# Moving the threshold search's lower-bound vector and the router's scaled logits from SBUF into spare columns of the `ps_m` PSUM banks

A Trainium2 kernel in raw Bass, reviewed for correctness before it was run.

## The reference

~~~python
import numpy as np
import jax
import jax.numpy as jnp
def _softmax(x, axis=-1):
    return jax.nn.softmax(x, axis=axis)
def _gelu(x):
    return jax.nn.gelu(x, approximate=True)
def _silu(x):
    return jax.nn.silu(x)
def _sigmoid(x):
    return jax.nn.sigmoid(x)
def _layernorm(x, axis=-1, eps=1e-05):
    m = jnp.mean(x, axis=axis, keepdims=True)
    v = jnp.var(x, axis=axis, keepdims=True)
    return (x - m) / jnp.sqrt(v + eps)
def _scatter_add(tgt, idx, src, axis=0):
    return tgt.at[idx].add(src)
def _segment_sum(src, seg, n):
    return jax.ops.segment_sum(src, seg, n)
kernel_name = 'mk_xattn_ffn_d1_seqx_r4_51acaf'
def setup_inputs(seed: int=0):
    np.random.seed(seed)
    _w = jnp.asarray
    def _rec_inputs():
        import jax
        import jax.numpy as jnp
        _rk = jax.random.key(seed)
        x = -0.0002928 + 1 * jax.random.normal(jax.random.fold_in(_rk, 1), (8, 512, 256), jnp.float32)
        _lenS = 512 - jax.random.randint(jax.random.fold_in(_rk, 7), (8,), 0, max(1, 512 // 4) + 1, jnp.int32)
        _lenS2 = 64 - jax.random.randint(jax.random.fold_in(_rk, 8), (8,), 0, max(1, 64 // 4) + 1, jnp.int32)
        _ctx_1024P = jax.random.normal(jax.random.fold_in(_rk, 11), (8, 16, 256), jnp.float32)
        _ctx_1024c = jax.random.dirichlet(jax.random.fold_in(_rk, 511), 0.3 * jnp.ones((16,), jnp.float32), (8, 64))
        _ctx_1024t = jnp.einsum('bsk,bkd->bsd', _ctx_1024c, _ctx_1024P)
        _ctx_1024t = _ctx_1024t * jax.lax.rsqrt(jnp.mean(jnp.square(_ctx_1024t)) + 1e-12) * 0.953939
        ctx_1024 = -1.39393e-06 + 0.999914 * (_ctx_1024t + 0.3 * jax.random.normal(jax.random.fold_in(_rk, 611), (8, 64, 256), jnp.float32))
        _validS = jnp.arange(512)[None, :] < _lenS[:, None]
        _validS2 = jnp.arange(64)[None, :] < _lenS2[:, None]
        _causal = jnp.tril(jnp.ones((512, 512), dtype=bool))
        mask_BxSxS2_ff1 = jnp.where(jnp.ones((8, 512, 64), dtype=bool), 1.0, 0.0).astype(jnp.float32)
        return (x, ctx_1024, mask_BxSxS2_ff1)
    x, ctx_1024, mask_BxSxS2_ff1 = _rec_inputs()
    def _L0_xattn_setup():
        import jax, jax.numpy as jnp
        import numpy as np
        B, S, D, H = (2, 512, 256, 16)
        DK = D // H
        key = jax.random.key(seed)
        ks = jax.random.split(key, 12)
        sc = 1.0 / np.sqrt(D)
        return {'target': jax.random.normal(ks[0], (B, S, D), jnp.float32), 'source': jax.random.normal(ks[1], (B, S, D), jnp.float32), 'memory': jax.random.normal(ks[2], (B, S, D), jnp.float32), 'mask': jnp.ones((B, S, S), jnp.float32), 'WQ': jax.random.normal(ks[3], (D, D), jnp.float32) * sc, 'bQ': jnp.zeros((D,), jnp.float32), 'WK': jax.random.normal(ks[4], (D, D), jnp.float32) * sc, 'bK': jnp.zeros((D,), jnp.float32), 'WV': jax.random.normal(ks[5], (D, D), jnp.float32) * sc, 'bV': jnp.zeros((D,), jnp.float32), 'Wp': jax.random.normal(ks[6], (D, D), jnp.float32) * sc, 'bp': jnp.zeros((D,), jnp.float32)}
    _L0_xattn_all = _L0_xattn_setup()
    _L0_xattn_in = {k: v for k, v in _L0_xattn_all.items() if k in ('WQ', 'bQ', 'WK', 'bK', 'WV', 'bV', 'Wp', 'bp')}
    del _L0_xattn_all
    def _L0_ffn_setup():
        import jax, jax.numpy as jnp
        import numpy as np
        NUM_EXPERTS = 8
        HIDDEN = 256
        D_FF = 1024
        SCALE = 0.8
        SPARSITY = 0.1
        def _perturb_attractive(w, scale=SCALE, sparsity=SPARSITY):
            a = jnp.abs(w)
            flat = a.ravel()
            n = flat.shape[0]
            k = max(1, int(n * sparsity / 2))
            s = jnp.sort(flat)
            thr_bot = s[k - 1]
            thr_top = s[n - k]
            tier = jnp.where(a >= thr_top, -1.0, jnp.where(a <= thr_bot, 1.0, 0.0))
            return w + scale * w * tier
        def _stack_expert_params(w):
            pw = _perturb_attractive(w)
            return jnp.concatenate([w[None], jnp.broadcast_to(pw, (NUM_EXPERTS - 1,) + w.shape)], axis=0)
        key = jax.random.key(seed)
        ks = jax.random.split(key, 6)
        B, S, H, F, E = (2, 512, HIDDEN, D_FF, NUM_EXPERTS)
        return {'x': jax.random.normal(ks[0], (B, S, H), dtype=jnp.float32), 'W1': jax.random.normal(ks[1], (H, F), dtype=jnp.float32) * (1.0 / np.sqrt(H)), 'b1': jax.random.normal(ks[2], (F,), dtype=jnp.float32) * 0.02, 'W2': jax.random.normal(ks[3], (F, H), dtype=jnp.float32) * (1.0 / np.sqrt(F)), 'b2': jax.random.normal(ks[4], (H,), dtype=jnp.float32) * 0.02, 'ln_gamma': jnp.ones((H,), dtype=jnp.float32), 'ln_beta': jnp.zeros((H,), dtype=jnp.float32), 'Wr': jax.random.normal(ks[5], (H, E), dtype=jnp.float32) * (1.0 / np.sqrt(H)), 'br': jnp.zeros((E,), dtype=jnp.float32)}
    _L0_ffn_all = _L0_ffn_setup()
    _L0_ffn_in = {k: v for k, v in _L0_ffn_all.items() if k in ('W1', 'b1', 'W2', 'b2', 'ln_gamma', 'ln_beta', 'Wr', 'br')}
    del _L0_ffn_all
    return {'x': x, 'ctx_1024': ctx_1024, 'mask_BxSxS2_ff1': mask_BxSxS2_ff1, 'L0_xattn_WQ': _L0_xattn_in['WQ'], 'L0_xattn_bQ': _L0_xattn_in['bQ'], 'L0_xattn_WK': _L0_xattn_in['WK'], 'L0_xattn_bK': _L0_xattn_in['bK'], 'L0_xattn_WV': _L0_xattn_in['WV'], 'L0_xattn_bV': _L0_xattn_in['bV'], 'L0_xattn_Wp': _L0_xattn_in['Wp'], 'L0_xattn_bp': _L0_xattn_in['bp'], 'L0_ffn_W1': _L0_ffn_in['W1'], 'L0_ffn_b1': _L0_ffn_in['b1'], 'L0_ffn_W2': _L0_ffn_in['W2'], 'L0_ffn_b2': _L0_ffn_in['b2'], 'L0_ffn_ln_gamma': _L0_ffn_in['ln_gamma'], 'L0_ffn_ln_beta': _L0_ffn_in['ln_beta'], 'L0_ffn_Wr': _L0_ffn_in['Wr'], 'L0_ffn_br': _L0_ffn_in['br']}
def reference(x, ctx_1024, mask_BxSxS2_ff1, L0_xattn_WQ, L0_xattn_bQ, L0_xattn_WK, L0_xattn_bK, L0_xattn_WV, L0_xattn_bV, L0_xattn_Wp, L0_xattn_bp, L0_ffn_W1, L0_ffn_b1, L0_ffn_W2, L0_ffn_b2, L0_ffn_ln_gamma, L0_ffn_ln_beta, L0_ffn_Wr, L0_ffn_br):
    import jax
    import jax.numpy as jnp
    def _L0_xattn_ref(target, source, memory, mask, WQ, bQ, WK, bK, WV, bV, Wp, bp):
        import jax, jax.numpy as jnp
        import numpy as np
        B, S, D, H = (2, 512, 256, 16)
        DK = D // H
        b = target.shape[0]
        Q = (target @ WQ + bQ).reshape(b, H, -1, DK)
        K = (source @ WK + bK).reshape(b, H, -1, DK)
        V = (memory @ WV + bV).reshape(b, H, -1, DK)
        scale = jnp.asarray(K.shape[-1], jnp.float32) ** 0.5
        QK_T = jnp.einsum('bhqd,bhkd->bhqk', Q, K)
        QK_T = QK_T * mask[:, None, :, :]
        attn = jax.nn.softmax(QK_T, axis=-1) / scale
        out = jnp.einsum('bhqk,bhkd->bhqd', attn, V)
        out = out.transpose(0, 2, 1, 3).reshape(b, -1, D)
        return out @ Wp + bp
    def _L0_ffn_ref(x, W1, b1, W2, b2, ln_gamma, ln_beta, Wr, br):
        import jax, jax.numpy as jnp
        import numpy as np
        NUM_EXPERTS = 8
        HIDDEN = 256
        D_FF = 1024
        SCALE = 0.8
        SPARSITY = 0.1
        def _perturb_attractive(w, scale=SCALE, sparsity=SPARSITY):
            a = jnp.abs(w)
            flat = a.ravel()
            n = flat.shape[0]
            k = max(1, int(n * sparsity / 2))
            s = jnp.sort(flat)
            thr_bot = s[k - 1]
            thr_top = s[n - k]
            tier = jnp.where(a >= thr_top, -1.0, jnp.where(a <= thr_bot, 1.0, 0.0))
            return w + scale * w * tier
        def _stack_expert_params(w):
            pw = _perturb_attractive(w)
            return jnp.concatenate([w[None], jnp.broadcast_to(pw, (NUM_EXPERTS - 1,) + w.shape)], axis=0)
        mu = jnp.mean(x, axis=-1, keepdims=True)
        var = jnp.mean(jnp.square(x - mu), axis=-1, keepdims=True)
        h = (x - mu) * jax.lax.rsqrt(var + 1e-05) * ln_gamma + ln_beta
        logits = jnp.einsum('bsh,he->bse', h, Wr) + br
        probs = jax.nn.softmax(logits, axis=-1)
        W1s = _stack_expert_params(W1)
        b1s = _stack_expert_params(b1)
        W2s = _stack_expert_params(W2)
        b2s = _stack_expert_params(b2)
        pre = jnp.einsum('bsh,ehf->besf', x, W1s) + b1s[None, :, None, :]
        act = jax.nn.gelu(pre)
        y = jnp.einsum('besf,efh->besh', act, W2s) + b2s[None, :, None, :]
        out = jnp.einsum('bse,besh->bsh', probs, y)
        return out
    x = x + _L0_xattn_ref(_layernorm(x, axis=-1), ctx_1024, ctx_1024, mask_BxSxS2_ff1, L0_xattn_WQ, L0_xattn_bQ, L0_xattn_WK, L0_xattn_bK, L0_xattn_WV, L0_xattn_bV, L0_xattn_Wp, L0_xattn_bp)
    x = x + _L0_ffn_ref(_layernorm(x, axis=-1), L0_ffn_W1, L0_ffn_b1, L0_ffn_W2, L0_ffn_b2, L0_ffn_ln_gamma, L0_ffn_ln_beta, L0_ffn_Wr, L0_ffn_br)
    return x
_drawn_inputs = setup_inputs
def setup_inputs(seed=0):
    import zlib
    import numpy as np
    out = dict(_drawn_inputs(seed))
    spreads = {'L0_xattn_bQ': (0.0, 0.1),
     'L0_xattn_bK': (0.0, 0.1),
     'L0_xattn_bV': (0.0, 0.442),
     'L0_xattn_bp': (0.0, 0.1),
     'L0_ffn_ln_gamma': (1.0, 0.6),
     'L0_ffn_ln_beta': (0.0, 0.8),
     'L0_ffn_br': (0.0, 0.8)}
    factors = {'L0_ffn_b1': 6.481, 'L0_ffn_b2': 3.768}
    for name, (base, spread) in spreads.items():
        noise = np.random.default_rng([zlib.crc32(name.encode()), seed]).standard_normal(out[name].shape)
        drawn = base * np.exp(spread * noise) if base else spread * noise
        out[name] = jnp.asarray(drawn.astype(out[name].dtype))
    for name, factor in factors.items():
        out[name] = (out[name] * factor).astype(out[name].dtype)
    return out
~~~

## The kernel before

This version passed the check below.

Parts that the change does not touch are left out, as marked.

~~~python
from contextlib import ExitStack
import concourse.bass as bass
from concourse import mybir
ALU = mybir.AluOpType
ACT = mybir.ActivationFunctionType
AX = mybir.AxisListType
F32 = mybir.dt.float32
F32R = mybir.dt.float32r
BF16 = mybir.dt.bfloat16
U16 = mybir.dt.uint16
U32 = mybir.dt.uint32
P = 128
EPS = 1e-5
SPARSITY = 0.1
SCALE = 0.8
BITS = (15, 16)
AHEAD = 3
class Signal:
    def __init__(self, handle, per):
        self.handle, self.per = handle, per
    def at(self, batch, count=None):
        return (batch + 1) * self.per + (self.per if count is None else count)
def build_program(nc, x, ctx_in, mask, WQ, bQ, WK, bK, WV, bV, Wp, bp,
                  W1, b1, W2, b2, gamma, beta, Wr, br, out):
    B, S, D = x.shape
    CT = ctx_in.shape[1]
    F = W1.shape[1]
    E = Wr.shape[1]
    H = 16
    DK = D // H
    NT = S // P
    DC = D // P
    FC = F // P
    HH = H // 2
    R = S // H
    C = S // R
    CC = C // NT
    G = H // 2
    VW = 2 * DK + 2
    KC = B * CT // P
# ... lines 41 to 44 left out
    SEARCH_N = [D * F, D * F, D * F, D * F, F, F, D, D]
    RANKS = [rank(n, s % 2 == 0) for s, n in enumerate(SEARCH_N)]
    NS = len(RANKS)
    WN = D * F // P
    ctx = ExitStack()
    def sb(name, shape, dt=F32):
        return ctx.enter_context(nc.sbuf_tensor(name, shape, dt))
    def sig(name, per=1):
        s = Signal(ctx.enter_context(nc.semaphore(name)), per)
        signals.append(s)
        return s
    def sem(name):
        return ctx.enter_context(nc.semaphore(name))
    signals = []
    ps_s, ps_l, ps_y, ps_m = (ctx.enter_context(nc.psum_tensor(f"ps_{n}", [P, 2, 512], F32)) for n in "slym")
    q_scr = nc.dram_tensor("q_scr", [2, B, H, DK, C, R], F32, kind="Internal").ap()
    v_scr = nc.dram_tensor("v_scr", [B, CT, D], F32, kind="Internal").ap()
    k_scr = nc.dram_tensor("k_scr", [B, CT, D], F32, kind="Internal").ap()
    kh_scr = nc.dram_tensor("kh_scr", [B, P, 2 * DC * CT], F32, kind="Internal").ap()
    xt_scr = nc.dram_tensor("xt_scr", [B, P, DC * S], F32, kind="Internal").ap()
    acc_scr = nc.dram_tensor("acc_scr", [B, P, NT * (D + 1)], F32, kind="Internal").ap()
# ... lines 66 to 80 left out
    kv = view(region_a, 4 * DC * D + KC * D, 2, KC, D)
    kk = view(region_a, 4 * DC * D + 3 * KC * D, KC, D)
    sc = view(region_a, 0, NT, H * CT)
    pT = view(region_a, 4 * H * CT, 2, G * P)
    wraw = view(region_b, 0, 2, WN)
    x2T = view(region_b, 0, DC, S)
    g = view(region_b, DC * S, 4, S)
    keep = view(region_b, DC * S + 4 * S, NT, D)
    wagain = view(region_a, 0, 2, WN)
    tier = view(region_a, 2 * WN, WN)
    cT = [view(r, 0, DC, B * CT) for r in region_c]
    kT = [view(r, DC * B * CT, DC, B * CT) for r in region_c]
    gs = [view(r, 0, 4, S) for r in region_c]
    wkv = [view(r, 0, 2, DC, D) for r in region_d]
    oT = [view(r, 0, DC, S) for r in region_d]
    ident = sb("ident", [P, P])
    ones = sb("ones", [P, P])
    ones_bf = sb("ones_bf", [P, 2], BF16)
    mhalf = sb("mhalf", [P, NT])
    epsb = sb("epsb", [P, NT])
    wqp = [sb(f"wqp_{n}", [P, 2, DC, D], F32R) for n in ("hi", "lo")]
    bq = sb("bq", [P, DC])
    rows = sb("rows", [P, 3, D])
    bkb, bvb, bpb = (rows[:, n, :] for n in range(3))
    w1s = [sb(f"w1_{n}", [P, DC * F], F32R) for n in ("hi", "lo")]
    w2s = [sb(f"w2_{n}", [P, FC * D], F32R) for n in ("hi", "lo")]
    bias = sb("bias", [P, 2, FC + DC])
    b2row = sb("b2row", [P, 2, D])
    gam = sb("gam", [P, DC])
    bet = sb("bet", [P, DC])
    wr = sb("wr", [P, DC, E])
    gw = sb("gw", [P, DC, E])
    bw = sb("bw", [P, DC, E])
    brb = sb("brb", [P, E])
    rc = sb("rc", [P, E])
    key = sb("key", [P, 4, WN], U16)
    skey = sb("skey", [P, 4, FC], U16)
    ind = [sb(f"ind{n}", [P, WN], BF16) for n in range(4)]
    sind = sb("sind", [P, 4, FC])
    sabs = sb("sabs", [P, FC + DC])
    ranks = sb("ranks", [P, NS])
    prefix = sb("prefix", [P, NS])
    cand = sb("cand", [P, NS])
    low = sb("low", [P, NS])
    half = sb("half", [P, 2])
    below = sb("below", [P, NS])
    cnt = sb("cnt", [P, NS])
    fail = sb("fail", [P, NS])
    fcnt = sb("fcnt", [P, NS])
    smark = sb("smark", [P, 4, FC], U16)
    thr = sb("thr", [P, NS, 2], U16)
    xa = sb("xa", [P, NT, D])
    x2 = sb("x2", [P, NT, D])
    mk = sb("mk", [P, NT, CT])
    stat = sb("stat", [P, NT, 6])
    mv = [sb(f"mv{n}", [P, NT, 2]) for n in range(2)]
    var = [sb(f"var{n}", [P, NT]) for n in range(2)]
    rstd = [sb(f"rstd{n}", [P, NT]) for n in range(2)]
    nmean = [sb(f"nmean{n}", [P, NT]) for n in range(2)]
    shiftby = [sb(f"shiftby{n}", [P, NT]) for n in range(2)]
    rvar = sb("rvar", [P, NT])
    rrstd = sb("rrstd", [P, NT])
    carry = sb("carry", [P, 1])
    tick = sb("tick", [P, 1])
    xh = [xa, sb("xh1", [P, NT, D])]
    xhT = [sb(f"xhT_{n}", [P, DC, S], F32R) for n in ("hi", "lo")]
    qn = [sb(f"qn_{n}", [P, DC, S], F32R) for n in ("hi", "lo")]
    qs = [sb(f"qs_{n}", [P, DC, S], F32R) for n in ("hi", "lo")]
    kbd = sb("kbd", [P, 2, DC, HH, CT], F32R)
    vbd = sb("vbd", [P, G, VW])
    mx = sb("mx", [P, NT, H])
    rs = sb("rs", [P, 2, H])
    on = sb("on", [P, NT, D])
    x2s = [sb(f"x2s_{n}", [P, DC, S], F32R) for n in ("hi", "lo")]
    lg = sb("lg", [P, NT, E])
    lt = sb("lt", [P, NT, E])
    lmx = sb("lmx", [P, NT])
    s8 = sb("s8", [P, NT])
    s7 = sb("s7", [P, NT])
    p0 = sb("p0", [P, NT])
    acc = sb("acc", [P, NT, D + 1])
    ld_w4 = [sem(f"ld_w{n}") for n in "qkvp"]
    ld_bq = sem("ld_bq")
    ld_route = sem("ld_route")
    ld_row = [sem(f"ld_row_{n}") for n in ("bk", "bv", "bp")]
    ld_ctx = sem("ld_ctx")
    ld_w = [sem(f"ld_w{n}") for n in "12"]
# ... lines 168 to 191 left out
    key_ready = sem("key_ready")
    state_ready = sem("state_ready")
    key_mark = sem("key_mark")
    thr_ready = sem("thr_ready")
# ... lines 196 to 206 left out
    below_step = sig("below_step")
    cand_step = sig("cand_step")
    low_step = sig("low_step")
    half_step = sig("half_step")
    x_in = sig("x_in", 16)
# ... lines 212 to 247 left out
    r_rstd = sig("r_rstd")
    r_step = sig("r_step", 4)
    r_exp = sig("r_exp")
    r_sum = sig("r_sum", 3)
# ... lines 252 to 265 left out
    def three(eng, out_ap, a, b, first=True, last=True):
        eng.matmul(out_ap, a[0], b[0], start=first, stop=False)
        eng.matmul(out_ap, a[0], b[1], start=False, stop=False)
        return eng.matmul(out_ap, a[1], b[0], start=False, stop=last)
    def wait(eng, signal, batch, count=None):
        value = signal.at(batch, count)
        if not (isinstance(value, int) and value <= 0):
# ... lines 273 to 278 left out
    TURN = (BITS[0] - AHEAD) // 4
# ... lines 280 to 294 left out
    def _(sp):
# ... lines 296 to 335 left out
        def load_row(n, v):
            sp.dma_start(rows[:, n, :], v.rearrange("(a d) -> a d", a=1).to_broadcast([P, D])).then_inc(ld_row[n], 16)
        with nc.allow_non_contiguous_dma(reason="small vectors laid out by partition"):
            sp.dma_start(ctxt[:], ctx_in.rearrange("b t d -> (b t) d").rearrange("(k p) d -> p k d", p=P)).then_inc(ld_ctx, 16)
# ... lines 340 to 352 left out
            load_w(3, Wp)
            sp.dma_start(b2row[:, 0, :], b2.rearrange("(a d) -> a d", a=1).to_broadcast([P, D])).then_inc(ld_b2row, 16)
            sp.dma_start(gam[:], gamma.rearrange("(c p) -> p c", p=P)).then_inc(ld_route, 16)
            sp.dma_start(bet[:], beta.rearrange("(c p) -> p c", p=P)).then_inc(ld_route, 16)
            sp.dma_start(wr[:], Wr.rearrange("(c p) e -> p c e", p=P)).then_inc(ld_route, 16)
            sp.dma_start(brb[:], br.rearrange("(a e) -> a e", a=1).to_broadcast([P, E])).then_inc(ld_route, 16)
        sp.wait_ge(kv_biased, KC)
        sp.dma_start(k_scr.rearrange("b t d -> (b t) d").rearrange("(k p) d -> p k d", p=P), kv[:, 0]).then_inc(kv_out, 16)
# ... lines 361 to 434 left out
    def _(pe):
# ... lines 436 to 441 left out
            for c in range(DC):
                for t in range(NT):
                    mm = pe.transpose(ps_s[:, c, t * P:(t + 1) * P], xh[0][:, t, c * P:(c + 1) * P], ident[:])
            mm.then_inc(xT_turned.handle, 1)
        def queries(b):
            wait(pe, xT_hi, b)
            wait(pe, xT_lo, b)
            if not isinstance(b, int) or b > 0:
                wait(pe, pT_ready, b - 1, 2)
            for m in range(DC):
                for c in range(DC):
                    mm = three(pe, ps_s[:, m, :], w_of(0, c, slice(m * P, (m + 1) * P)),
                               [t[:, c, :] for t in xhT], c == 0, c == DC - 1)
                mm.then_inc(q_product.handle, 1)
        def scores(b, j, m):
            if j == 0:
                wait(pe, q_in, b)
                wait(pe, k_in, b)
                wait(pe, x2_ready, b - 1, m + 1)
            elif (j, m) in ((1, 1), (2, 0)):
                wait(pe, x2T_ready, b - 1)
                wait(pe, s_masked, b, DC * (j - 1) + m + 1)
            else:
                wait(pe, s_masked, b, DC * (j - 1) + m + 1)
            three(pe, ps_s[:, m, :], [t[:, m, j * P:(j + 1) * P] for t in qs],
                  [kbd[:, n, m].rearrange("p h k -> p (h k)") for n in range(2)]).then_inc(s_product.handle, 1)
        def turn_probs(b, j, last=False):
            wait(pe, p_exp, b, j + 1)
            if j == 0:
                wait(pe, s_masked, b)
            elif j == 1 and not last:
                wait(pe, xT_lo, b + 1)
            elif j == 2 and not last:
                wait(pe, q_lo, b + 1)
            else:
                wait(pe, pT_ready, b, j)
            for n in range(G):
                mm = pe.transpose(ps_s[:, n // 4, (n % 4) * P:(n % 4 + 1) * P], sc[:, j, n * P:(n + 1) * P], ident[:])
            mm.then_inc(p_turned.handle, 1)
        def values(b, j):
            wait(pe, pT_ready, b, j + 1)
            if j == 0:
                wait(pe, v_in, b)
                wait(pe, r_step, b - 1, 1)
            else:
                wait(pe, o_norm, b, j)
            for n in range(G):
                mm = pe.matmul(ps_m[:, 0, n * VW:(n + 1) * VW], pT[:, j % 2, n * P:(n + 1) * P], vbd[:, n, :],
                               start=True, stop=True)
            mm.then_inc(o_product.handle, 1)
        def turn_output(b):
            wait(pe, o_norm, b)
            wait(pe, pT_ready, b)
            for c in range(DC):
                for t in range(NT):
                    mm = pe.transpose(ps_s[:, c, t * P:(t + 1) * P], on[:, t, c * P:(c + 1) * P], ident[:])
            mm.then_inc(o_turned.handle, 1)
        def project(b):
            wait(pe, oT_hi, b)
            wait(pe, oT_lo, b)
            for t in range(NT):
                for c in range(DC):
                    mm = three(pe, ps_s[:, t // 2, (t % 2) * D:(t % 2) * D + D],
                               [o[:, c, t * P:(t + 1) * P] for o in oT], w_of(1, c, slice(0, D)), c == 0, c == DC - 1)
                if t % 2:
                    mm.then_inc(a_product.handle, 1)
        def turn_x2(b):
            wait(pe, ln[1]["xhat"], b)
            wait(pe, x2_ready, b)
            if not isinstance(b, int) or b + 1 < B:
                wait(pe, s_masked, b + 1, 3)
            for c in range(DC):
                for t in range(NT):
                    mm = pe.transpose(ps_s[:, c, t * P:(t + 1) * P], xh[1][:, t, c * P:(c + 1) * P], ident[:])
            mm.then_inc(x2_turned.handle, 1)
        def router(b, t):
            if t == 0:
                wait(pe, x2T_ready, b)
            for c in range(DC):
                mm = pe.matmul(ps_m[:, 0, t * E:(t + 1) * E], x2T[:, c, t * P:(t + 1) * P], gw[:, c, :],
                               start=c == 0, stop=c == DC - 1)
            if t == NT - 1:
                mm.then_inc(r_product.handle, 1)
        def hidden(e, b, f):
            s = ex[e]
            if f == 0:
                wait(pe, s["x2_hi"], b)
# ... lines 529 to 548 left out
        def count(k, s):
            wait(pe, below_step, k - 1)
            wait(pe, ind_ready, k, s + 1)
            for c in range(WN // P):
                mm = pe.matmul(ps_m[:, 1, s:s + 1], ind[s][:, c * P:(c + 1) * P], ones_bf[:, 0:1],
                               start=c == 0, stop=c == WN // P - 1)
            mm.then_inc(ind_counted.handle, 1)
        def total(k):
            wait(pe, cnt_ready, k)
            pe.matmul(ps_m[:, 1, NS:2 * NS], ones[:], cnt[:], start=True, stop=True).then_inc(total_ready.handle, 1)
        def keys_values(n, dst):
            pe.wait_ge(proj_lo[n + 1], 1)
# ... lines 561 to 568 left out
        for c in range(DC):
            for k in range(KC):
                mm = pe.transpose(ps_m[:, c, k * P:(k + 1) * P], ctxt[:, k, c * P:(c + 1) * P], ident[:])
        mm.then_inc(ctx_turned, 1)
        pe.wait_ge(ctx_lo, 1)
# ... lines 574 to 603 left out
        for c in range(DC):
            mm = pe.matmul(ps_m[:, 0, 0:E], ones[:], bw[:, c, :], start=c == 0, stop=c == DC - 1)
        mm.then_inc(route_sum, 1)
        for s in range(4):
# ... lines 608 to 708 left out
    def _(act):
# ... lines 710 to 735 left out
        def router_exp(b):
            wait(act, r_step, b)
            act.activation(lt[:], lg[:], ACT.Exp).then_inc(r_exp.handle, 1)
        def gelu(e, b, f):
            s = ex[e]
# ... lines 741 to 751 left out
        act.wait_ge(ctx_turned, 1)
        act.activation(cT[0], ps_m[:], ACT.Copy).then_inc(ctx_hi, 1)
        high_queries_input(0)
        act.wait_ge(ld_w[0], 16)
# ... lines 756 to 809 left out
    def _(pool):
# ... lines 811 to 819 left out
        pool.wait_ge(eye_ready, 2)
        root = float(DK) ** 0.5
        pool.memset(vbd[0:CT, :, 2 * DK:2 * DK + 1], root).then_inc(eye_ready, 1)
        pool.wait_ge(eye_ready, 3)
# ... lines 824 to 826 left out
        def rsqrt(n, b):
# ... lines 828 to 830 left out
            wait(pool, s["rstd"], b)
            pool.tensor_tensor(shiftby[n][:], nmean[n][:], rstd[n][:], ALU.mult).then_inc(s["shift"].handle, 1)
        def normalise(n, b, src, *tiles):
            s = ln[n]
            if 0 in tiles:
                wait(pool, s["shift"], b)
                wait(pool, xT_turned if n == 0 else x2_turned, b - 1)
                pool.tensor_tensor(tick[:], mhalf[:, 0:1], mhalf[:, 0:1], ALU.add)
            for t in tiles:
                pool.tensor_scalar(xh[n][:, t, :], src[:, t, :], rstd[n][:, t:t + 1], shiftby[n][:, t:t + 1],
                                   ALU.mult, ALU.add).then_inc(s["xhat"].handle, 1)
        def shift(b, j):
            wait(pool, s_max, b, j + 1)
            m = sc[:, j, :].rearrange("p (h k) -> p h k", k=CT)
            pool.tensor_tensor(m, m, mx[:, j, :].unsqueeze(2).to_broadcast([P, H, CT]), ALU.subtract).then_inc(s_shifted.handle, 1)
        def router_rsqrt(b):
            wait(pool, r_step, b - 1, 1)
            pool.tensor_tensor(rvar[:], rstd[1][:], rstd[1][:], ALU.mult).then_inc(r_var.handle, 1)
            wait(pool, r_var, b, 1)
            pool.tensor_tensor(rvar[:], rvar[:], mv[1][:, :, 1], ALU.mult).then_inc(r_var.handle, 1)
            wait(pool, r_var, b, 2)
            pool.tensor_tensor(rvar[:], rvar[:], epsb[:], ALU.add).then_inc(r_var.handle, 1)
            wait(pool, r_var, b)
            pool.tensor_tensor(rrstd[:], rvar[:], mhalf[:], ALU.pow).then_inc(r_rstd.handle, 1)
        def bias_residual(b):
            wait(pool, xr_in, b)
            for t in range(NT):
                i = pool.tensor_tensor(x2[:, t, :], x2[:, t, :], bpb, ALU.add)
            i.then_inc(xr_biased.handle, 1)
        def low_part(e, b, f):
            s = ex[e]
            wait(pool, s["g_hi"], b, f + 1)
            wait(pool, s["y_step"], b if f >= 4 else b - 1, f - 3 if f >= 4 else f + 5)
            pool.tensor_tensor(gs[1][:, f % 4, :], g[:, f % 4, :], gs[0][:, f % 4, :].bitcast(F32), ALU.subtract).then_inc(s["g_lo"].handle, 1)
        rsqrt(0, 0)
        normalise(0, 0, xa, 0, 1, 2, 3)
        for n, ws in enumerate((w1s, w2s)):
            pool.wait_ge(w_hi, n + 1)
            pool.tensor_tensor(ws[1][:], wraw[:, n, :], ws[0][:].bitcast(F32), ALU.subtract).then_inc(w_lo, 1)
        shift(0, 0)
        shift(0, 1)
# ... lines 872 to 874 left out
        def body(i, rnd, first=False, last=False, turn=False):
            more = not isinstance(i, int) or i + 2 < B
            def low(f):
                if not first:
                    low_part(0, i - 1, f)
            shift(i, 2)
            shift(i, 3)
            bias_residual(i)
            low(0)
            if more:
                rsqrt(0, i + 2)
            low(1)
            if more:
                normalise(0, i + 2, xa, 0)
            low(2)
            low(3)
            low(4)
            low(5)
            if more:
                normalise(0, i + 2, xa, 1)
# ... lines 895 to 899 left out
            if more:
                normalise(0, i + 2, xa, 2)
            low(6)
            low(7)
            if more:
                normalise(0, i + 2, xa, 3)
# ... lines 906 to 912 left out
    def _(dve):
        def split(dst, src, hi_signal, hi_value, lo_signal):
            dve.tensor_copy(dst[0], src).then_inc(hi_signal, 1)
            dve.wait_ge(hi_signal, hi_value)
            dve.tensor_tensor(dst[1], src, dst[0].bitcast(F32), ALU.subtract).then_inc(lo_signal, 1)
        def stats(n, b, src):
            s = ln[n]
# ... lines 920 to 925 left out
            wait(dve, s["mean"], b)
            dve.tensor_scalar(var[n][:], mv[n][:, :, 1], EPS, None, ALU.add).then_inc(s["var"].handle, 1)
            dve.tensor_scalar(nmean[n][:], mv[n][:, :, 0], -1.0, None, ALU.mult).then_inc(s["var"].handle, 1)
        def low_queries_input(b):
            wait(dve, xT_hi, b)
            dve.tensor_tensor(xhT[1][:], ps_s[:], xhT[0][:].bitcast(F32), ALU.subtract).then_inc(xT_lo.handle, 1)
        def low_queries(b):
            for m in range(DC):
                wait(dve, q_hi, b, m + 1)
                dve.scalar_tensor_tensor(qn[1][:, m, :], ps_s[:, m, :], bq[:, m:m + 1], qn[0][:, m, :].bitcast(F32),
                                         ALU.add, ALU.subtract).then_inc(q_lo.handle, 1)
        def low_x2(b):
            wait(dve, ex[0]["x2_hi"], b)
            dve.tensor_tensor(x2s[1][:], x2T, x2s[0][:].bitcast(F32), ALU.subtract).then_inc(ex[0]["x2_lo"].handle, 1)
        def mask_scores(b, j, n):
            m = sc[:, j, :].rearrange("p (h k) -> p h k", k=CT)
            if j == 0 and n == 0:
                wait(dve, mask_in, b)
            wait(dve, p_turned, b - 1, j + 1)
            wait(dve, s_product, b, DC * j + n + 1)
            dve.tensor_tensor(m[:, n * HH:(n + 1) * HH], ps_s[:, n, :].rearrange("p (h k) -> p h k", k=CT),
                              mk[:, j, :].unsqueeze(1).to_broadcast([P, HH, CT]), ALU.mult).then_inc(s_masked.handle, 1)
        def top_scores(b, j):
            wait(dve, s_masked, b, DC * (j + 1))
            dve.tensor_reduce(mx[:, j, :], sc[:, j, :].rearrange("p (h k) -> p h k", k=CT), AX.X, ALU.max).then_inc(s_max.handle, 1)
        def normalise_output(b, j):
            o = ps_m[:, 0, 0:G * VW].rearrange("p (g v) -> p g v", v=VW)
            wait(dve, o_product, b, j + 1)
            dve.reciprocal(rs[:, j % 2, :].rearrange("p (g o) -> p g o", o=2), o[:, :, 2 * DK:VW]).then_inc(o_recip.handle, 1)
            wait(dve, o_recip, b, j + 1)
            if j == 0:
                wait(dve, o_turned, b - 1)
            for a in range(2):
                i = dve.tensor_tensor(
                    on[:, j, :].rearrange("p (g v) -> p g v", v=2 * DK)[:, :, a * DK:(a + 1) * DK],
                    o[:, :, a * DK:(a + 1) * DK],
                    rs[:, j % 2, :].rearrange("p (g o) -> p g o", o=2)[:, :, a:a + 1].to_broadcast([P, G, DK]), ALU.mult)
            i.then_inc(o_norm.handle, 1)
        def low_output(b):
            wait(dve, oT_hi, b)
            dve.tensor_tensor(oT[1], ps_s[:], oT[0].bitcast(F32), ALU.subtract).then_inc(oT_lo.handle, 1)
        def add_residual(b):
            wait(dve, xr_biased, b)
            for n in range(2):
                wait(dve, a_product, b, n + 1)
                half_x2 = x2[:, 2 * n:2 * n + 2, :].rearrange("p t d -> p (t d)")
                dve.tensor_tensor(half_x2, ps_s[:, n, :], half_x2, ALU.add).then_inc(x2_ready.handle, 1)
            wait(dve, x2_ready, b)
        def split_x2(b):
            wait(dve, xt_in, b)
            if isinstance(b, int) and b == 0:
                wait(dve, ex[0]["h_product"], B - 1)
            else:
                wait(dve, ex[1]["h_product"], b - 1)
            split([t[:] for t in x2s], x2T, ex[1]["x2_hi"].handle, ex[1]["x2_hi"].at(b), ex[1]["x2_lo"].handle)
        def over(ap):
            return ap.unsqueeze(2).to_broadcast([P, NT, E])
        def logits(b):
            wait(dve, r_product, b)
            wait(dve, r_rstd, b)
            dve.tensor_tensor(lg[:], ps_m[:, 0, 0:NT * E].rearrange("p (t e) -> p t e", e=E), over(rrstd[:]), ALU.mult).then_inc(r_step.handle, 1)
            wait(dve, r_step, b, 1)
            dve.tensor_tensor(lg[:], lg[:], rc[:].unsqueeze(1).to_broadcast([P, NT, E]), ALU.add).then_inc(r_step.handle, 1)
            wait(dve, r_step, b, 2)
            dve.tensor_reduce(lmx[:], lg[:], AX.X, ALU.max).then_inc(r_step.handle, 1)
            wait(dve, r_step, b, 3)
            dve.tensor_tensor(lg[:], lg[:], over(lmx[:]), ALU.subtract).then_inc(r_step.handle, 1)
        def probabilities(b):
            wait(dve, r_exp, b)
            dve.tensor_reduce(s8[:], lt[:], AX.X, ALU.add).then_inc(r_sum.handle, 1)
            dve.tensor_reduce(s7[:], lt[:, :, 1:E], AX.X, ALU.add).then_inc(r_sum.handle, 1)
            wait(dve, r_sum, b, 2)
            dve.reciprocal(s8[:], s8[:]).then_inc(r_sum.handle, 1)
            wait(dve, r_sum, b)
            wait(dve, ex[0]["acc_io"], b - 1)
            dve.tensor_tensor(p0[:], lt[:, :, 0], s8[:], ALU.mult).then_inc(r_probs.handle, 1)
            dve.tensor_tensor(acc[:, :, D], s7[:], s8[:], ALU.mult).then_inc(r_probs.handle, 1)
        def base(e, b):
            s = ex[e]
            if e == 0:
                wait(dve, r_probs, b)
                wait(dve, keep_in, b)
            else:
                wait(dve, s["acc_io"], b)
            for t in range(NT):
                weight = p0[:, t:t + 1] if e == 0 else acc[:, t, D:D + 1]
                onto = keep[:, t, :] if e == 0 else acc[:, t, 0:D]
                dve.scalar_tensor_tensor(onto, b2row[:, e, :], weight, onto, ALU.mult, ALU.add).then_inc(s["based"].handle, 1)
        def mix(e, b):
            s = ex[e]
            wait(dve, s["y_step"], b)
            wait(dve, s["based"], b)
            for t in range(NT):
                weight = p0[:, t:t + 1] if e == 0 else acc[:, t, D:D + 1]
                onto = keep[:, t, :] if e == 0 else acc[:, t, 0:D]
                dve.scalar_tensor_tensor(acc[:, t, 0:D], ps_y[:, t // 2, (t % 2) * D:(t % 2) * D + D], weight, onto,
                                         ALU.mult, ALU.add).then_inc(s["mixed"].handle, 1)
        def halfword(ap, upper):
            return ap.bitcast(U16).rearrange("p (n two) -> p n two", two=2)[:, :, upper]
        small = [(slice(0, FC), slice(0, FC)), (slice(0, FC), slice(0, FC)),
                 (slice(0, DC), slice(FC, FC + DC)), (slice(0, DC), slice(FC, FC + DC))]
        key_of = [[0, 0, 1, 1], [0, 2, 1, 3]]
        def compare(k, rnd, s):
            wait(dve, cand_step, k - 1)
            wait(dve, ind_counted, k - 1, s + 1)
            dve.tensor_scalar(ind[s][:], key[:, key_of[rnd][s], :], cand[:, s:s + 1], None, ALU.is_le).then_inc(ind_ready.handle, 1)
        def compare_small(k):
            dve.tensor_tensor(sind[:], skey[:], cand[:, 4:NS].unsqueeze(2).to_broadcast([P, 4, FC]), ALU.is_le).then_inc(sind_ready.handle, 1)
        def compares(k, rnd):
            for s in range(4):
                compare(k, rnd, s)
            compare_small(k)
        def counts(k):
            wait(dve, total_ready, k - 1)
            wait(dve, sind_ready, k)
            dve.tensor_reduce(cnt[:, 4:NS], sind[:], AX.X, ALU.add).then_inc(cnt_ready.handle, 1)
            wait(dve, ind_counted, k)
            dve.tensor_copy(cnt[:, 0:4], ps_m[:, 1, 0:4]).then_inc(cnt_ready.handle, 1)
        def decide(k):
            wait(dve, total_ready, k)
            totals = ps_m[:, 1, NS:2 * NS]
            dve.tensor_tensor(fail[:], totals, ranks[:], ALU.is_lt).then_inc(failed.handle, 1)
            wait(dve, failed, k)
            wait(dve, low_step, k - 1)
            wait(dve, half_step, k - 1)
            dve.scalar_tensor_tensor(cand[:], fail[:], half[:, 0:1], low[:], ALU.mult, ALU.add).then_inc(cand_step.handle, 1)
            dve.tensor_tensor(fcnt[:], totals, fail[:], ALU.mult).then_inc(below_step.handle, 1)
            wait(dve, cand_step, k)
            dve.tensor_scalar(low[:], cand[:], half[:, 1:2], None, ALU.subtract).then_inc(low_step.handle, 1)
            wait(dve, below_step, k)
            dve.tensor_tensor(below[:], below[:], fcnt[:], ALU.max)
            wait(dve, low_step, k)
            dve.tensor_scalar(half[:], half[:], 0.5, None, ALU.mult).then_inc(half_step.handle, 1)
        def start_round(bits):
            dve.memset(below[:], 0.0).then_inc(state_ready, 1)
            dve.memset(cand[:], float(2 ** (bits - 1) - 1)).then_inc(state_ready, 1)
            dve.memset(low[:], float(2 ** (bits - 2) - 1)).then_inc(state_ready, 1)
            dve.memset(half[:, 0:1], float(2 ** (bits - 1))).then_inc(state_ready, 1)
            dve.memset(half[:, 1:2], float(2 ** (bits - 3))).then_inc(state_ready, 1)
        def take_prefix():
            dve.tensor_scalar(prefix[:], cand[:], 0.5, None, ALU.add).then_inc(state_ready, 1)
        def second_round():
            wait(dve, cand_step, BITS[0] - 1)
            wait(dve, half_step, BITS[0] - 1)
            wait(dve, ind_counted, BITS[0] - 1)
            take_prefix()
            dve.wait_ge(state_ready, NS + 6)
            marks = 1
            for n in range(2):
                dve.wait_ge(key_ready, 8 + 2 * n)
                for s in range(2):
                    dve.tensor_scalar(ind[s][:].bitcast(U16), key[:, n, :], prefix[:, 2 * n + s:2 * n + s + 1], 65535.0,
                                      ALU.not_equal, ALU.mult).then_inc(key_mark, 1)
                marks += 2
                dve.wait_ge(key_mark, marks)
                dve.tensor_tensor(key[:, n, :], ind[0][:].bitcast(U16), key[:, 2 + n, :], ALU.max).then_inc(key_ready, 1)
                dve.tensor_tensor(key[:, 2 + n, :], ind[1][:].bitcast(U16), key[:, 2 + n, :], ALU.max).then_inc(key_ready, 1)
            for s, (sk, v) in enumerate(small):
                mark = smark[:, s, sk]
                dve.tensor_scalar(mark, skey[:, s, sk], prefix[:, 4 + s:5 + s], 65535.0, ALU.not_equal, ALU.mult).then_inc(key_mark, 1)
                marks += 1
                dve.wait_ge(key_mark, marks)
                dve.tensor_tensor(skey[:, s, sk], mark, halfword(bias[:, 0, v], 0), ALU.max).then_inc(key_ready, 1)
            dve.tensor_copy(thr[:, :, 1], prefix[:]).then_inc(thr_ready, 1)
            dve.tensor_tensor(ranks[:], ranks[:], below[:], ALU.subtract).then_inc(state_ready, 1)
            dve.wait_ge(thr_ready, 1)
            dve.wait_ge(state_ready, NS + 7)
            start_round(BITS[1])
            dve.wait_ge(state_ready, NS + 12)
            dve.wait_ge(key_ready, 16)
        def split_projection(n, dst):
            dve.wait_ge(ld_w4[n], 16)
            src = stage[:, n * DC * D:(n + 1) * DC * D].rearrange("p (c d) -> p c d", d=D)
            if n == 0:
                src = src.rearrange("p c (h d) -> p c d h", d=DK)
                dst = [w.rearrange("p c (d h) -> p c d h", d=DK) for w in dst]
            for c in range(DC):
                dve.tensor_copy(dst[0][:, c], src[:, c]).then_inc(proj_hi[n], 1)
            dve.wait_ge(proj_hi[n], DC)
            for c in range(DC):
                i = dve.tensor_tensor(dst[1][:, c], src[:, c], dst[0][:, c].bitcast(F32), ALU.subtract)
            i.then_inc(proj_lo[n], 1)
        def bias_context(n, src, row):
            dve.wait_ge(ld_row[n], 16)
            for k in range(KC):
                dve.wait_ge(kv_product, n * KC + 2 * (k // 2) + 2)
                dve.tensor_tensor(kv[:, n, k, :], src[:, k // 2, (k % 2) * D:(k % 2) * D + D], row, ALU.add).then_inc(kv_biased, 1)
        def keys_of(n):
            dve.wait_ge(ld_w[n], 16)
            dve.tensor_scalar(key[:, n, :], halfword(wraw[:, n, :], 1), 0x7FFF, None, ALU.bitwise_and).then_inc(key_ready, 1)
        dve.memset(skey[:], 65535.0).then_inc(key_mark, 1)
        split_projection(1, [w[:, 0] for w in wkv])
        dve.wait_ge(ctx_hi, 1)
        dve.tensor_tensor(cT[1], ps_m[:], cT[0].bitcast(F32), ALU.subtract).then_inc(ctx_lo, 1)
        wait(dve, x_in, 0)
        stats(0, 0, xa)
# ... lines 1122 to 1132 left out
        for s, (sk, v) in enumerate(small):
            dve.tensor_scalar(skey[:, s, sk], halfword(bias[:, 0, v], 1), 0x7FFF, None, ALU.bitwise_and).then_inc(key_ready, 1)
        for s, r in enumerate(RANKS):
            dve.memset(ranks[:, s:s + 1], float(r)).then_inc(state_ready, 1)
        start_round(BITS[0])
        dve.wait_ge(state_ready, NS + 5)
        dve.wait_ge(key_ready, 6)
        compares(0, 0)
        dve.wait_ge(k_hi, 1)
        dve.tensor_tensor(kT[1], ps_l[:], kT[0].bitcast(F32), ALU.subtract).then_inc(k_lo, 1)
        counts(0)
        dve.wait_ge(ld_route, 64)
        for c in range(DC):
            dve.tensor_scalar(bw[:, c, :], wr[:, c, :], bet[:, c:c + 1], None, ALU.mult).then_inc(route_w, 1)
            dve.tensor_scalar(gw[:, c, :], wr[:, c, :], gam[:, c:c + 1], None, ALU.mult).then_inc(route_w, 1)
        mask_scores(0, 0, 0)
        mask_scores(0, 0, 1)
# ... lines 1150 to 1164 left out
        dve.wait_ge(route_sum, 1)
        dve.tensor_tensor(rc[:], ps_m[:, 0, 0:E], brb[:], ALU.add).then_inc(route_ready, 1)
        counts(2)
        wait(dve, x_in, 1)
# ... lines 1169 to 1249 left out
        def perturb(dst, w, mag, tr, s, done):
            limit = thr[:].rearrange("p s two -> p (s two)").bitcast(F32)
            def done_then(ins):
                steps[0] += 1
                ins.then_inc(tier_step, 1)
                dve.wait_ge(tier_step, steps[0])
            done_then(dve.tensor_scalar(mag.bitcast(U32), w.bitcast(U32), 0x7FFFFFFF, None, ALU.bitwise_and))
            done_then(dve.tensor_scalar(tr, mag, limit[:, s:s + 1], -2.0, ALU.is_ge, ALU.mult))
            done_then(dve.scalar_tensor_tensor(tr, mag, limit[:, s + 1:s + 2], tr, ALU.is_le, ALU.add))
            done_then(dve.tensor_scalar(tr, tr, -1.0, SCALE, ALU.max, ALU.mult))
            dve.scalar_tensor_tensor(dst, tr, 1.0, w, ALU.add, ALU.mult).then_inc(done, 1)
        def last_expert():
            wait(dve, cand_step, sum(BITS) - 1)
            take_prefix()
            dve.wait_ge(state_ready, NS + 13)
            dve.tensor_copy(thr[:, :, 0], prefix[:]).then_inc(thr_ready, 1)
            dve.wait_ge(thr_ready, 2)
# ... lines 1267 to 1287 left out
        def perturbed_expert(b, first=False):
# ... lines 1289 to 1292 left out
            for f in range(FC):
                wait(dve, s["g_hi"], b, f + 1)
                wait(dve, s["y_step"], b if f >= 4 else b - 1, f - 3 if f >= 4 else f + 5)
                dve.tensor_tensor(gs[1][:, f % 4, :], g[:, f % 4, :], gs[0][:, f % 4, :].bitcast(F32), ALU.subtract).then_inc(s["g_lo"].handle, 1)
            base(1, b)
        perturbed_expert(0, first=True)
# ... lines 1299 to 1302 left out
_INS = ["x", "ctx_1024", "mask_BxSxS2_ff1", "L0_xattn_WQ", "L0_xattn_bQ", "L0_xattn_WK", "L0_xattn_bK",
        "L0_xattn_WV", "L0_xattn_bV", "L0_xattn_Wp", "L0_xattn_bp", "L0_ffn_W1", "L0_ffn_b1", "L0_ffn_W2",
        "L0_ffn_b2", "L0_ffn_ln_gamma", "L0_ffn_ln_beta", "L0_ffn_Wr", "L0_ffn_br"]
def kernel(**inputs):
# ... lines 1307 to 1311 left out
    for name in _INS:
        a = np.ascontiguousarray(inputs[name])
        arrays["in_" + name] = a
        args.append(nc.dram_tensor("in_" + name, a.shape, mybir.dt.from_np(a.dtype), kind="ExternalInput").ap())
    args.append(nc.dram_tensor("out_x", inputs["x"].shape, F32, kind="ExternalOutput").ap())
# ... lines 1317 to 1319 left out
~~~

## The change

The bisection state `low` and the first intermediate of the router logits no longer live in SBUF. They use columns of `ps_m` that no matmul addresses after the context transposes at the start: columns 16 to 23 of bank 1 for `low`, and columns 480 to 511 of bank 0 for `lgr`. The Vector engine reads and writes them there, next to the totals and router products it already reads from those banks. The PE's wait before the next batch's attention-times-values product moves from the first to the second router step, so bank 0 is not written until `lgr` has been read.

~~~diff
--- before.py
+++ after.py
@@ -120,9 +120,10 @@
     sabs = sb("sabs", [P, FC + DC])
     ranks = sb("ranks", [P, NS])
     prefix = sb("prefix", [P, NS])
     cand = sb("cand", [P, NS])
-    low = sb("low", [P, NS])
+    low = ps_m[:, 1, 2 * NS:3 * NS]
+    lgr = ps_m[:, 0, 512 - NT * E:512].rearrange("p (t e) -> p t e", e=E)
     half = sb("half", [P, 2])
     below = sb("below", [P, NS])
     cnt = sb("cnt", [P, NS])
     fail = sb("fail", [P, NS])
@@ -481,9 +482,9 @@
         def values(b, j):
             wait(pe, pT_ready, b, j + 1)
             if j == 0:
                 wait(pe, v_in, b)
-                wait(pe, r_step, b - 1, 1)
+                wait(pe, r_step, b - 1, 2)
             else:
                 wait(pe, o_norm, b, j)
             for n in range(G):
                 mm = pe.matmul(ps_m[:, 0, n * VW:(n + 1) * VW], pT[:, j % 2, n * P:(n + 1) * P], vbd[:, n, :],
@@ -982,11 +983,11 @@
             return ap.unsqueeze(2).to_broadcast([P, NT, E])
         def logits(b):
             wait(dve, r_product, b)
             wait(dve, r_rstd, b)
-            dve.tensor_tensor(lg[:], ps_m[:, 0, 0:NT * E].rearrange("p (t e) -> p t e", e=E), over(rrstd[:]), ALU.mult).then_inc(r_step.handle, 1)
+            dve.tensor_tensor(lgr, ps_m[:, 0, 0:NT * E].rearrange("p (t e) -> p t e", e=E), over(rrstd[:]), ALU.mult).then_inc(r_step.handle, 1)
             wait(dve, r_step, b, 1)
-            dve.tensor_tensor(lg[:], lg[:], rc[:].unsqueeze(1).to_broadcast([P, NT, E]), ALU.add).then_inc(r_step.handle, 1)
+            dve.tensor_tensor(lg[:], lgr, rc[:].unsqueeze(1).to_broadcast([P, NT, E]), ALU.add).then_inc(r_step.handle, 1)
             wait(dve, r_step, b, 2)
             dve.tensor_reduce(lmx[:], lg[:], AX.X, ALU.max).then_inc(r_step.handle, 1)
             wait(dve, r_step, b, 3)
             dve.tensor_tensor(lg[:], lg[:], over(lmx[:]), ALU.subtract).then_inc(r_step.handle, 1)
@@ -1047,20 +1048,20 @@
             dve.tensor_tensor(fail[:], totals, ranks[:], ALU.is_lt).then_inc(failed.handle, 1)
             wait(dve, failed, k)
             wait(dve, low_step, k - 1)
             wait(dve, half_step, k - 1)
-            dve.scalar_tensor_tensor(cand[:], fail[:], half[:, 0:1], low[:], ALU.mult, ALU.add).then_inc(cand_step.handle, 1)
+            dve.scalar_tensor_tensor(cand[:], fail[:], half[:, 0:1], low, ALU.mult, ALU.add).then_inc(cand_step.handle, 1)
             dve.tensor_tensor(fcnt[:], totals, fail[:], ALU.mult).then_inc(below_step.handle, 1)
             wait(dve, cand_step, k)
-            dve.tensor_scalar(low[:], cand[:], half[:, 1:2], None, ALU.subtract).then_inc(low_step.handle, 1)
+            dve.tensor_scalar(low, cand[:], half[:, 1:2], None, ALU.subtract).then_inc(low_step.handle, 1)
             wait(dve, below_step, k)
             dve.tensor_tensor(below[:], below[:], fcnt[:], ALU.max)
             wait(dve, low_step, k)
             dve.tensor_scalar(half[:], half[:], 0.5, None, ALU.mult).then_inc(half_step.handle, 1)
         def start_round(bits):
             dve.memset(below[:], 0.0).then_inc(state_ready, 1)
             dve.memset(cand[:], float(2 ** (bits - 1) - 1)).then_inc(state_ready, 1)
-            dve.memset(low[:], float(2 ** (bits - 2) - 1)).then_inc(state_ready, 1)
+            dve.memset(low, float(2 ** (bits - 2) - 1)).then_inc(state_ready, 1)
             dve.memset(half[:, 0:1], float(2 ** (bits - 1))).then_inc(state_ready, 1)
             dve.memset(half[:, 1:2], float(2 ** (bits - 3))).then_inc(state_ready, 1)
         def take_prefix():
             dve.tensor_scalar(prefix[:], cand[:], 0.5, None, ALU.add).then_inc(state_ready, 1)
~~~

## The check

The check is the build for the chip, then a run in the instruction-level simulator with its race detector on. The run must end, and the outputs must be finite and agree with the reference within bounds. The ways it can end:

A. it passes
B. a data race: two accesses to the same memory (SBUF, PSUM or DRAM) that nothing orders, a PSUM bank conflict among them
C. a semaphore race: a wait that different increments can meet, or an increment or clear that is not ordered with a wait and can change what the wait sees
D. deadlock or hang: instructions wait on each other for ever, whether the build finds the cycle, the simulator stops, or the run times out
E. NaN or inf turns up in an output or on the way
F. wrong values: finite, but they differ from the reference by more than the check allows
G. a read of memory that was never written or still holds another tile's data, or an access out of bounds
H. the build refuses the kernel: no space, an operand or instruction that the hardware rules do not allow, or a check of the builder such as low-precision accumulation
I. the chip stops the program with an error

## The review, before the run

**Columns.** With NS = 8, NT = 4 and E = 8, bank 1 of `ps_m` holds counts in 0:4, totals in 8:16 and now `low` in 16:24. Bank 0 holds values in 0:272 (G*VW = 8*34), router products in 0:32 and now `lgr` in 480:512. Nothing visible overlaps after the context transposes, which fill both banks once at the start.

**`low`, first write.** The first `start_round` memset follows `dve.wait_ge(ctx_hi, 1)` and the DVE's own read of `ps_m` for `cT[1]`. The transposes and ACT's copy are therefore finished. `dve.wait_ge(state_ready, NS + 5)` covers all five memsets before `compares(0, 0)`.

**`low` against PE in bank 1.** This is the main risk, because any overlap of PE and DVE in one bank is a conflict even at different columns.
- `decide(k)` starts with `wait(dve, total_ready, k)`, so every count and the total of step k have landed.
- The PE's next access to bank 1 is `count(k+1, s)`, which waits for `below_step` of k and for `ind_ready, k, s + 1` at the new k.
- `below_step` alone would be too early, since it fires before `low` is rewritten. `ind_ready` closes the gap: `compare(k+1, s)` is issued after the `half` update, which is behind `wait(dve, low_step, k)`. The read of `low` is closed by `wait(dve, cand_step, k)`.

**`low`, second round.** `second_round` waits for `half_step` and `ind_counted` of step 14 before `start_round(BITS[1])`. It then waits for `NS + 12` before any new compare can release the PE.

**`start=True` in bank 1.** Counts and totals clear written-bits over the whole bank while `low` holds live data. The Trainium skill's PSUM page says only bits are cleared and bytes outside the output stay readable. The earlier version already relied on this: count column 0 is read after the `start` of columns 1 to 3. No matmul accumulates onto `low` or `lgr`, so their bits do not matter.

**`lgr` in bank 0.** `logits` waits for `r_product`, which fires on the last router tile. It writes `lgr`, waits for `r_step` 1, and reads `lgr` in the add that raises `r_step` to 2. The next PE writer of bank 0 is `values(b, 0)`, now behind `wait(pe, r_step, b - 1, 2)`. Leaving that count at 1 would have raced; 2 is the completion of the last `lgr` read. The later steps use only `lg` and `lmx`, in SBUF.

**Semaphore counts.** `r_step` still has four increments per batch, all from DVE. At b = 0 the threshold is `at(-1, 2)` = 2, within the initial allowance of `per` = 4 that the old threshold of 1 also used. The other waiters (`router_rsqrt` at 1, `router_exp` at 4) are unaffected.

**Deadlock.** Between `r_step` 1 and 2 the DVE waits only for its own first operation. The stronger PE wait adds no cycle.

**Operand rules.** Each changed instruction has at most one PSUM tensor input: `low` beside SBUF `fail`, the router product beside `rrstd`, `lgr` beside `rc`. All PSUM writes are fp32, and `half` is an SBUF pointer scalar. Both views are built after `ps_m` exists. Pool's nested `low(f)` is a separate local name.

**Numerics and initialisation.** The values are the same fp32 numbers, and the bisection values are small enough to be exact. Every read of `low` follows the memset or an earlier `decide`. Every read of `lgr` follows its own write.

**Least trust.** `low` must survive in bank 1 through the whole search, while counts and totals were short-lived. An omitted use of `ps_m`, such as a destination of `keys_values`, could overwrite it. The visible uses point elsewhere: keys in `ps_l`, queries and attention in `ps_s`, expert output in `ps_y`. A full-bank use before `count(0)` would have to be drained before the first `start_round` memset of `low` as well.

Chances: A 84%, B 7%, C 1%, D 1%, E 1%, F 3%, G 1%, H 2%, I 0%.

Forecast: A

## The result

The version passed the check. It also gave the right result on a Trainium2 chip.

## An earlier try

An earlier version of this change failed with a data race:

~~~text
PsumBankConflict: PSUM bank conflict (core 0): PE WRITE(ps_m) and the earlier DVE READ(ps_m) both use PSUM bank 6, partitions 0-31, and nothing orders them: the earlier instruction is DVE instruction #230 and engine PE is only synchronized with DVE instructions through #229. Two engines may not access one 2048-byte PSUM bank within the same 32-partition quadrant at the same time, reads included and whether or not their bytes overlap (here partitions 0-127 on DVE and 0-127 on PE): the bank is one single-ported RAM per partition and the hardware does not arbitrate. On trn2 the NEFF runs to completion and NRT reports TRAINIUM_NC_ERROR_TYPE_PSUM_COLLISION (NRT_EXEC_COMPLETED_WITH_ERR, code 1004), a colliding read can return corrupted data and a colliding Activation or DVE write is mostly dropped; measured for every pairing of a PE write, an Activation read or write and a DVE read or write in one block, clean across quadrants and across banks. Order the two with a semaphore wait, or put them on different banks. (neuron-cc's scheduler fences such pairs, in a pass concourse does not run; Tile serializes the accesses to each PSUM bank.)
[cut]
~~~

From that version to this one:

~~~diff
--- before.py
+++ after.py
@@ -477,19 +477,19 @@
             else:
                 wait(pe, pT_ready, b, j)
             for n in range(G):
                 mm = pe.transpose(ps_s[:, n // 4, (n % 4) * P:(n % 4 + 1) * P], sc[:, j, n * P:(n + 1) * P], ident[:])
             mm.then_inc(p_turned.handle, 1)
         def values(b, j):
             wait(pe, pT_ready, b, j + 1)
             if j == 0:
                 wait(pe, v_in, b)
-                wait(pe, r_step, b - 1, 1)
+                wait(pe, r_step, b - 1, 2)
             else:
                 wait(pe, o_norm, b, j)
             for n in range(G):
                 mm = pe.matmul(ps_m[:, 0, n * VW:(n + 1) * VW], pT[:, j % 2, n * P:(n + 1) * P], vbd[:, n, :],
                                start=True, stop=True)
             mm.then_inc(o_product.handle, 1)
         def turn_output(b):
             wait(pe, o_norm, b)
             wait(pe, pT_ready, b)
~~~

## Which parts matter

Each of these was run through the same check:

- the change without its part at lines 986 to 988 (from `dve.tensor_tensor(lg[:], ps_m[:, 0, 0:NT * E].rearrange("p (t e) -> p `) of the kernel before: passed the check
- the change without its part at lines 1051 to 1054 (from `dve.scalar_tensor_tensor(cand[:], fail[:], half[:, 0:1], low[:], ALU.m`) of the kernel before: passed the check
- the change without its part at lines 1062 to 1062 (from `dve.memset(low[:], float(2 ** (bits - 2) - 1)).then_inc(state_ready, 1`) of the kernel before: passed the check

## Why

The change puts live DVE data into two PSUM banks that PE also writes. Free columns are not enough for that. The PSUM page of the Trainium skill says that two engines on one bank and quadrant collide even at different columns. What keeps the version right is that every DVE access to the new columns ends before PE is let back into that bank.

**`lgr` in the first bank of `ps_m`.** `logits` waits for `r_product`, so the router matmuls have landed. Its multiply writes `lgr` and raises `r_step` by 1. Its add, `dve.tensor_tensor(lg[:], lgr, rc[:]...`, reads `lgr` and raises `r_step` by 1 again. The steps after that use only `lg` and `lmx`, in SBUF. Among the lines shown, the next PE write to this bank is `values` of the next batch, and at `j == 0` it now has `wait(pe, r_step, b - 1, 2)`.

In numbers, `r_step` has `per` = 4. For `values(1, 0)` the wait is `at(0, 2)` = 6: 4 present at the start, plus the multiply and the add of `logits(0)`. The starting 4 can be inferred from the code shown. `wait(dve, r_step, b, 1)` in `logits(0)` asks for 5 when only one increment of its own has been issued.

**The slip that breaks it.** The earlier try differed in this one count, 1 in place of 2, and failed. The tool named a PE write of `ps_m` against an earlier DVE read of `ps_m`, with PE synchronised through #229 and the read at #230. PE was one DVE instruction short, which fits the multiply as #229 and the add as #230. In the kernel before, a count of 1 was enough, because the add read `lg` in SBUF and only the multiply touched the bank.

The run without the part at lines 986 to 988 passed. There `lgr` is defined but unused, and the later wait is merely stricter than needed.

**`low` in the second bank.**
- `decide(k)` begins with `wait(dve, total_ready, k)`, so PE has finished the counts and the total of step k.
- `decide(k)` then reads `low` for `cand`, rewrites it, and passes `wait(dve, low_step, k)`.
- PE returns in `count(k + 1, s)`. Its wait on `below_step` could pass while `low` is still being written. `wait(pe, ind_ready, k, s + 1)`, at the new k, closes this.
- The compare that raises `ind_ready` first waits for `cand_step` of step k, which only `decide(k)` raises. It therefore stands after the whole of `decide(k)` in DVE's queue.

Two slips here were not run: dropping the `low_step` wait, and letting PE count on `below_step` alone. By the code, the second would leave the `low` write unordered with PE's next use of the bank. Without the `low_step` wait, only DVE's issue order would stand between that write and the compare that releases PE; whether that would fail is not shown.

Between rounds, `second_round` waits for `ind_counted` of the last first-round step before `start_round(BITS[1])` writes `low`. It then waits for `NS + 12`: 8 ranks, 5 memsets, 1 prefix, 1 rank update and 5 memsets.

**Written-bits and operands.** `start=True` on counts, totals and values clears bits over the bank. It does not clear data, and no matmul accumulates onto `low` or `lgr`. Each changed instruction has at most one PSUM tensor input and writes fp32.

**What is not settled.** The runs without lines 1051 to 1054 and without line 1062 passed, but they decide little. They restore `low[:]` where the change has `low`, while the definition `low = ps_m[:, 1, 2 * NS:3 * NS]` stays, so both name the same columns. No run isolates the ordering of `low`. It rests on the code and on the passes of the whole version.

## On a chip

The version also gave the right result on a Trainium2 chip, which agrees with this ordering. A right result on a chip would be weaker proof alone: the PSUM page says colliding accesses are not arbitrated and the outcome depends on overlap in time, so the simulator's ordering check is the stronger evidence here. Whether the change is faster is shown by nothing.

## The review in hindsight

The forecast was right. The step that decided it is "Leaving that count at 1 would have raced; 2 is the completion of the last `lgr` read." The earlier try, which differs only in that count, failed with a PE write against a DVE read of `ps_m`. The review also separated `below_step` from `ind_ready` for the second bank, where the first alone would have been too early.

Two small gaps remain. It took "the initial allowance of `per` = 4" as given, although `wait(dve, r_step, b, 1)` in `logits(0)`, which needs 5, points to it in visible code. Its inventory of the first bank left out the setup matmul `pe.matmul(ps_m[:, 0, 0:E], ones[:], bw[:, c, :]`. That write is closed by `dve.wait_ge(route_sum, 1)` before DVE forms `rc`, which the add in `logits` reads. Neither gap affects the outcome.

## What to carry to other kernels

When an intermediate moves from SBUF into a PSUM bank that PE also writes, find each access to it, read or write, and check that PE's next write to the bank waits for that access to complete; check also that PE's earlier writes to the bank have landed before that access. A semaphore count that was right while the next step read SBUF can become one too small. Judge by bank and quadrant, since unused columns give no protection against a collision. A run that restores only another spelling of the same view says nothing about where the data lives.
